# First full kernel for a conditioned attention block and a gated recurrent feed-forward, with hand-written semaphores across five engines

A Trainium2 kernel in raw Bass, reviewed for correctness before it was run.

## The reference

~~~python
import numpy as np
import jax
import jax.numpy as jnp
def _softmax(x, axis=-1):
    return jax.nn.softmax(x, axis=axis)
def _gelu(x):
    return jax.nn.gelu(x, approximate=True)
def _silu(x):
    return jax.nn.silu(x)
def _sigmoid(x):
    return jax.nn.sigmoid(x)
def _layernorm(x, axis=-1, eps=1e-05):
    m = jnp.mean(x, axis=axis, keepdims=True)
    v = jnp.var(x, axis=axis, keepdims=True)
    return (x - m) / jnp.sqrt(v + eps)
def _scatter_add(tgt, idx, src, axis=0):
    return tgt.at[idx].add(src)
def _segment_sum(src, seg, n):
    return jax.ops.segment_sum(src, seg, n)
kernel_name = 'mk_adaln_attn_ffn_d1_seqx_r4_61bf44'
def setup_inputs(seed: int=0):
    np.random.seed(seed)
    _w = jnp.asarray
    def _rec_inputs():
        import jax
        import jax.numpy as jnp
        _rk = jax.random.key(seed)
        x = -0.0003929 + 0.9999 * jax.random.normal(jax.random.fold_in(_rk, 1), (32, 64, 256), jnp.float32)
        _lenS = 64 - jax.random.randint(jax.random.fold_in(_rk, 7), (32,), 0, max(1, 64 // 4) + 1, jnp.int32)
        _lenS2 = 64 - jax.random.randint(jax.random.fold_in(_rk, 8), (32,), 0, max(1, 64 // 4) + 1, jnp.int32)
        itok_B_0_7 = jax.random.randint(jax.random.fold_in(_rk, 11), (32,), 0, 8, jnp.int32)
        itok_B_0_8 = jax.random.randint(jax.random.fold_in(_rk, 12), (32,), 0, 9, jnp.int32)
        return (x, itok_B_0_7, itok_B_0_8)
    x, itok_B_0_7, itok_B_0_8 = _rec_inputs()
    def _L0_cond_setup():
        import jax, jax.numpy as jnp
        import numpy as np
        S, O, H = (8, 256, 256)
        B, N = (32, 128)
        key = jax.random.key(seed)
        k1, k2, k3, k4 = jax.random.split(key, 4)
        x = jax.random.normal(k1, (B, N, H), dtype=jnp.float32)
        subject_id = jax.random.randint(k2, (B,), 0, S)
        wbound = jnp.sqrt(2.0 / 6.0) * jnp.sqrt(3.0 / H)
        weight = jax.random.uniform(k3, (S, O, H), minval=-wbound, maxval=wbound, dtype=jnp.float32)
        bbound = 1.0 / jnp.sqrt(H)
        bias = jax.random.uniform(k4, (S, O), minval=-bbound, maxval=bbound, dtype=jnp.float32)
        return {'x': x, 'subject_id': subject_id, 'weight': weight, 'bias': bias}
    _L0_cond_all = _L0_cond_setup()
    _L0_cond_in = {k: v for k, v in _L0_cond_all.items() if k in ('weight', 'bias')}
    del _L0_cond_all
    def _L0_attn_setup():
        import jax, jax.numpy as jnp
        import numpy as np
        DIM = 256
        N_HEADS = 16
        HEAD_DIM = DIM // N_HEADS
        FREQS = [31.0, 37.0, 41.0, 43.0, 47.0]
        TWO_PI = 2.0 * float(np.pi)
        key = jax.random.key(seed)
        ks = jax.random.split(key, 16)
        B, L = (2, 256)
        s = 0.02
        inp = {'x': jax.random.normal(ks[0], (B, L, DIM), dtype=jnp.float32), 'Wq': jax.random.normal(ks[1], (DIM, DIM), dtype=jnp.float32) * s, 'bq': jnp.zeros((DIM,), dtype=jnp.float32), 'Wk': jax.random.normal(ks[2], (DIM, DIM), dtype=jnp.float32) * s, 'bk': jnp.zeros((DIM,), dtype=jnp.float32), 'Wv': jax.random.normal(ks[3], (DIM, DIM), dtype=jnp.float32) * s, 'bv': jnp.zeros((DIM,), dtype=jnp.float32), 'Wo': jax.random.normal(ks[4], (DIM, DIM), dtype=jnp.float32) * s, 'bo': jnp.zeros((DIM,), dtype=jnp.float32), 'alpha': jax.random.normal(ks[5], (N_HEADS, len(FREQS)), dtype=jnp.float32) * 0.1, 'phi': jax.random.uniform(ks[6], (N_HEADS, len(FREQS)), dtype=jnp.float32) * TWO_PI, 'temperature': jnp.ones((1,), dtype=jnp.float32), 'gamma': jnp.ones((DIM,), dtype=jnp.float32), 'beta': jnp.zeros((DIM,), dtype=jnp.float32)}
        return inp
    _L0_attn_all = _L0_attn_setup()
    _L0_attn_in = {k: v for k, v in _L0_attn_all.items() if k in ('Wq', 'bq', 'Wk', 'bk', 'Wv', 'bv', 'Wo', 'bo', 'alpha', 'phi', 'temperature', 'gamma', 'beta')}
    del _L0_attn_all
    def _L0_cond2_setup():
        import jax, jax.numpy as jnp
        import numpy as np
        LN_EPS = 1e-05
        key = jax.random.key(seed)
        ks = jax.random.split(key, 8)
        B, S, H, A, L = (32, 512, 256, 64, 10)
        return {'hidden_states': jax.random.normal(ks[0], (B, S, H), dtype=jnp.float32), 'language_ids': jax.random.randint(ks[1], (B,), 0, L, dtype=jnp.int64), 'W1': jax.random.normal(ks[2], (L, H, A), dtype=jnp.float32) * (1.0 / np.sqrt(H)), 'b1': jnp.zeros((L, A), dtype=jnp.float32), 'W2': jax.random.normal(ks[3], (L, A, H), dtype=jnp.float32) * (1.0 / np.sqrt(A)), 'b2': jnp.zeros((L, H), dtype=jnp.float32), 'gamma': jnp.ones((L, H), dtype=jnp.float32), 'beta': jnp.zeros((L, H), dtype=jnp.float32)}
    _L0_cond2_all = _L0_cond2_setup()
    _L0_cond2_in = {k: v for k, v in _L0_cond2_all.items() if k in ('W1', 'b1', 'W2', 'b2', 'gamma', 'beta')}
    del _L0_cond2_all
    def _L0_ffn_setup():
        import jax, jax.numpy as jnp
        import numpy as np
        from jax import lax
        T, B, I, M, O = (64, 64, 256, 256, 256)
        def _xavier(key, shape):
            fan_out, fan_in = shape
            limit = float(np.sqrt(6.0 / (fan_in + fan_out)))
            return jax.random.uniform(key, shape, jnp.float32, -limit, limit)
        key = jax.random.key(seed)
        ks = jax.random.split(key, 9)
        x = jax.random.normal(ks[0], (T, B, I), jnp.float32)
        return {'x': x, 'wf': _xavier(ks[1], (M, I)), 'uf': _xavier(ks[2], (M, M)), 'bf': jnp.zeros((M,), jnp.float32), 'wi': _xavier(ks[3], (M, I)), 'ui': _xavier(ks[4], (M, M)), 'bi': jnp.zeros((M,), jnp.float32), 'wc': _xavier(ks[5], (M, I)), 'uc': _xavier(ks[6], (M, M)), 'bc': jnp.zeros((M,), jnp.float32), 'wo': _xavier(ks[7], (O, I)), 'uo': _xavier(ks[8], (O, M)), 'bo': jnp.zeros((O,), jnp.float32), 'in_c': jnp.zeros((M,), jnp.float32)}
    _L0_ffn_all = _L0_ffn_setup()
    _L0_ffn_in = {k: v for k, v in _L0_ffn_all.items() if k in ('wf', 'uf', 'bf', 'wi', 'ui', 'bi', 'wc', 'uc', 'bc', 'wo', 'uo', 'bo', 'in_c')}
    del _L0_ffn_all
    return {'x': x, 'itok_B_0_7': itok_B_0_7, 'itok_B_0_8': itok_B_0_8, 'L0_cond_weight': _L0_cond_in['weight'], 'L0_cond_bias': _L0_cond_in['bias'], 'L0_attn_Wq': _L0_attn_in['Wq'], 'L0_attn_bq': _L0_attn_in['bq'], 'L0_attn_Wk': _L0_attn_in['Wk'], 'L0_attn_bk': _L0_attn_in['bk'], 'L0_attn_Wv': _L0_attn_in['Wv'], 'L0_attn_bv': _L0_attn_in['bv'], 'L0_attn_Wo': _L0_attn_in['Wo'], 'L0_attn_bo': _L0_attn_in['bo'], 'L0_attn_alpha': _L0_attn_in['alpha'], 'L0_attn_phi': _L0_attn_in['phi'], 'L0_attn_temperature': _L0_attn_in['temperature'], 'L0_attn_gamma': _L0_attn_in['gamma'], 'L0_attn_beta': _L0_attn_in['beta'], 'L0_cond2_W1': _L0_cond2_in['W1'], 'L0_cond2_b1': _L0_cond2_in['b1'], 'L0_cond2_W2': _L0_cond2_in['W2'], 'L0_cond2_b2': _L0_cond2_in['b2'], 'L0_cond2_gamma': _L0_cond2_in['gamma'], 'L0_cond2_beta': _L0_cond2_in['beta'], 'L0_ffn_wf': _L0_ffn_in['wf'], 'L0_ffn_uf': _L0_ffn_in['uf'], 'L0_ffn_bf': _L0_ffn_in['bf'], 'L0_ffn_wi': _L0_ffn_in['wi'], 'L0_ffn_ui': _L0_ffn_in['ui'], 'L0_ffn_bi': _L0_ffn_in['bi'], 'L0_ffn_wc': _L0_ffn_in['wc'], 'L0_ffn_uc': _L0_ffn_in['uc'], 'L0_ffn_bc': _L0_ffn_in['bc'], 'L0_ffn_wo': _L0_ffn_in['wo'], 'L0_ffn_uo': _L0_ffn_in['uo'], 'L0_ffn_bo': _L0_ffn_in['bo'], 'L0_ffn_in_c': _L0_ffn_in['in_c']}
def reference(x, itok_B_0_7, itok_B_0_8, L0_cond_weight, L0_cond_bias, L0_attn_Wq, L0_attn_bq, L0_attn_Wk, L0_attn_bk, L0_attn_Wv, L0_attn_bv, L0_attn_Wo, L0_attn_bo, L0_attn_alpha, L0_attn_phi, L0_attn_temperature, L0_attn_gamma, L0_attn_beta, L0_cond2_W1, L0_cond2_b1, L0_cond2_W2, L0_cond2_b2, L0_cond2_gamma, L0_cond2_beta, L0_ffn_wf, L0_ffn_uf, L0_ffn_bf, L0_ffn_wi, L0_ffn_ui, L0_ffn_bi, L0_ffn_wc, L0_ffn_uc, L0_ffn_bc, L0_ffn_wo, L0_ffn_uo, L0_ffn_bo, L0_ffn_in_c):
    import jax
    import jax.numpy as jnp
    def _L0_cond_ref(x, subject_id, weight, bias):
        import jax, jax.numpy as jnp
        import numpy as np
        S, O, H = (8, 256, 256)
        B, N = (32, 128)
        W = weight[subject_id]
        b = bias[subject_id]
        y = jnp.einsum('bnh,boh->bno', x, W) + b[:, None, :]
        return y
    def _L0_attn_ref(x, Wq, bq, Wk, bk, Wv, bv, Wo, bo, alpha, phi, temperature, gamma, beta):
        import jax, jax.numpy as jnp
        import numpy as np
        DIM = 256
        N_HEADS = 16
        HEAD_DIM = DIM // N_HEADS
        FREQS = [31.0, 37.0, 41.0, 43.0, 47.0]
        TWO_PI = 2.0 * float(np.pi)
        B, L, D = x.shape
        H, hd = (N_HEADS, HEAD_DIM)
        q = (x @ Wq.T + bq).reshape(B, L, H, hd).transpose(0, 2, 1, 3)
        k = (x @ Wk.T + bk).reshape(B, L, H, hd).transpose(0, 2, 1, 3)
        v = (x @ Wv.T + bv).reshape(B, L, H, hd).transpose(0, 2, 1, 3)
        sim = jnp.einsum('bhid,bhjd->bhij', q, k) / jnp.sqrt(jnp.asarray(hd, x.dtype))
        temp = jnp.abs(temperature)[0] + 0.1
        sim = sim / temp
        scores = jnp.zeros_like(sim)
        for fi, freq in enumerate(FREQS):
            a = alpha[:, fi][None, :, None, None]
            p = phi[:, fi][None, :, None, None]
            scores = scores + a * jnp.sin(TWO_PI * sim / freq + p)
        w = jax.nn.sigmoid(scores)
        w = w / (jnp.sum(w, axis=-1, keepdims=True) + 1e-10)
        out = jnp.einsum('bhij,bhjd->bhid', w, v)
        out = out.transpose(0, 2, 1, 3).reshape(B, L, D)
        out = out @ Wo.T + bo
        mu = jnp.mean(out, axis=-1, keepdims=True)
        var = jnp.mean(jnp.square(out - mu), axis=-1, keepdims=True)
        return (out - mu) / jnp.sqrt(var + 1e-05) * gamma + beta
    def _L0_cond2_ref(hidden_states, language_ids, W1, b1, W2, b2, gamma, beta):
        import jax, jax.numpy as jnp
        import numpy as np
        LN_EPS = 1e-05
        w1 = W1[language_ids]
        w2 = W2[language_ids]
        h = jnp.einsum('bsh,bha->bsa', hidden_states, w1) + b1[language_ids][:, None, :]
        h = jax.nn.relu(h)
        adapted = jnp.einsum('bsa,bah->bsh', h, w2) + b2[language_ids][:, None, :]
        x = hidden_states + adapted
        mean = jnp.mean(x, axis=-1, keepdims=True)
        var = jnp.mean(jnp.square(x - mean), axis=-1, keepdims=True)
        normed = (x - mean) * jax.lax.rsqrt(var + LN_EPS)
        return normed * gamma[language_ids][:, None, :] + beta[language_ids][:, None, :]
    def _L0_ffn_ref(x, wf, uf, bf, wi, ui, bi, wc, uc, bc, wo, uo, bo, in_c):
        import jax, jax.numpy as jnp
        import numpy as np
        from jax import lax
        T, B, I, M, O = (64, 64, 256, 256, 256)
        def _xavier(key, shape):
            fan_out, fan_in = shape
            limit = float(np.sqrt(6.0 / (fan_in + fan_out)))
            return jax.random.uniform(key, shape, jnp.float32, -limit, limit)
        batch = x.shape[1]
        c0 = jnp.broadcast_to(in_c, (batch, in_c.shape[0]))
        def step(c, xt):
            ft = jax.nn.sigmoid(xt @ wf.T + c @ uf.T + bf)
            it = jax.nn.sigmoid(xt @ wi.T + c @ ui.T + bi)
            gt = jnp.tanh(xt @ wc.T + c @ uc.T + bc)
            c = ft * c + it * gt
            return (c, None)
        c_final, _ = lax.scan(step, c0, x)
        h = jnp.tanh(jnp.einsum('tbi,oi->tbo', x, wo) + c_final @ uo.T + bo)
        return h
    x = x + _L0_attn_ref(_L0_cond_ref(x, itok_B_0_7, L0_cond_weight, L0_cond_bias), L0_attn_Wq, L0_attn_bq, L0_attn_Wk, L0_attn_bk, L0_attn_Wv, L0_attn_bv, L0_attn_Wo, L0_attn_bo, L0_attn_alpha, L0_attn_phi, L0_attn_temperature, L0_attn_gamma, L0_attn_beta)
    x = x + _L0_ffn_ref(_L0_cond2_ref(x, itok_B_0_8, L0_cond2_W1, L0_cond2_b1, L0_cond2_W2, L0_cond2_b2, L0_cond2_gamma, L0_cond2_beta), L0_ffn_wf, L0_ffn_uf, L0_ffn_bf, L0_ffn_wi, L0_ffn_ui, L0_ffn_bi, L0_ffn_wc, L0_ffn_uc, L0_ffn_bc, L0_ffn_wo, L0_ffn_uo, L0_ffn_bo, L0_ffn_in_c)
    return x
_drawn_inputs = setup_inputs
def setup_inputs(seed=0):
    import zlib
    import numpy as np
    out = dict(_drawn_inputs(seed))
    spreads = {'L0_attn_bq': (0.0, 2.0),
     'L0_attn_bk': (0.0, 2.0),
     'L0_attn_bv': (0.0, 0.1),
     'L0_attn_bo': (0.0, 0.1),
     'L0_attn_gamma': (1.0, 0.2),
     'L0_attn_beta': (0.0, 0.1),
     'L0_cond2_b1': (0.0, 0.38),
     'L0_cond2_b2': (0.0, 0.1),
     'L0_cond2_gamma': (1.0, 0.2),
     'L0_cond2_beta': (0.0, 0.1),
     'L0_ffn_bf': (0.0, 0.354),
     'L0_ffn_bi': (0.0, 0.438),
     'L0_ffn_bc': (0.0, 0.1),
     'L0_ffn_bo': (0.0, 0.1),
     'L0_ffn_in_c': (0.0, 2.0)}
    factors = {'L0_attn_Wq': 37.878, 'L0_attn_Wk': 33.647, 'L0_attn_alpha': 25.688, 'L0_attn_phi': 30.087}
    for name, (base, spread) in spreads.items():
        noise = np.random.default_rng([zlib.crc32(name.encode()), seed]).standard_normal(out[name].shape)
        drawn = base * np.exp(spread * noise) if base else spread * noise
        out[name] = jnp.asarray(drawn.astype(out[name].dtype))
    for name, factor in factors.items():
        out[name] = (out[name] * factor).astype(out[name].dtype)
    return out
~~~

## The kernel

A first version; none has passed the check yet.

The kernel handles the 32 sequences in four groups of eight, with features on partitions and tokens along the free axis. Heads are separated by a block-masked copy of q and a zero-padded v, so that full-width matmuls serve sixteen heads of width 16. The sine arguments are reduced to a 20-bit integer phase by a mask before the Sin activation. The recurrence runs inside each group after the second layer norm. The output projection and x1 of all groups stay in SBUF until the final cell state is known, and a short tail then finishes and stores the result.

~~~python
import math
from contextlib import ExitStack
import concourse.bass as bass
from concourse import mybir
P = 128
F32 = mybir.dt.float32
I32 = mybir.dt.int32
ALU = mybir.AluOpType
ACT = mybir.ActivationFunctionType
B, L, D = 32, 64, 256
KC = D // P
H, HD = 16, 16
GB = 8
NG = B // GB
NT = GB * L
BP = GB // 2
HC = H // KC
HQ = H // 4
HN = BP * L
A = 64
NF = 5
FREQS = (31.0, 37.0, 41.0, 43.0, 47.0)
NSUB, NLANG = 8, 10
EPS_LN, EPS_W = 1e-5, 1e-10
GATES = 3
WC_COLS = KC * D + KC
WA_COLS = KC * A + 3 * KC
W2_COLS = D + 1
TURN_BITS = 20
TURN = float(1 << TURN_BITS)
PI_LOW = 3.1415925
ROUND = 1.5 * 2.0 ** 23
TWO_PI_HI = 6.28125
TWO_PI_LO = 2 * math.pi - TWO_PI_HI
C_BQ, C_BK, C_BO, C_GAMMA, C_BETA, C_BOUT = 0, 2, 4, 6, 8, 10
C_TEMP, C_EPS = 12, 13
C_ALPHA = 14
C_PHI = C_ALPHA + H * NF
C_COLS = C_PHI + H * NF
DVE_LINKS = 24
def build(nc, x_in, ids_in, small_in, cond_in, down_in, up_in, wq_in, wk_in, wv_in, bv_in, wo_in,
          gate_w_in, gate_u_in, gate_b_in, c0_in, c0t_in, wout_in, uout_in, eye_in, out):
    with ExitStack() as ctx:
        def sb(name, shape, dt=F32):
            return ctx.enter_context(nc.sbuf_tensor(name, shape, dt))
        def pb(name, shape, dt=F32):
            return ctx.enter_context(nc.psum_tensor(name, shape, dt))
        def sem(name):
            return ctx.enter_context(nc.semaphore(name))
        ids = sb("ids", [1, 2 * B], I32)
        small = sb("small", [P, C_COLS])
        wq = sb("wq", [P, KC, D])
        wk = sb("wk", [P, KC, D])
        wv = sb("wv", [P, KC, D])
        bv = sb("bv", [P, D])
        wo = sb("wo", [P, 2, HQ, D])
        gate_w = sb("gate_w", [P, KC, 2, GATES * P])
        gate_u = sb("gate_u", [P, KC, 2, GATES * P])
        gate_b = sb("gate_b", [P, GATES * P])
        wout = sb("wout", [P, KC, D])
        uout = sb("uout", [P, KC, D])
        eye = sb("eye", [P, P])
        mean_w = sb("mean_w", [P, P])
        pair_ones = sb("pair_ones", [P, 32])
        qs = sb("qs", [P, 4])
        bqs = sb("bqs", [P, KC])
        phase = sb("phase", [P, H * NF])
        turns = sb("turns", [P, H * NF])
        xg = sb("xg", [P, KC, NT])
        wc = sb("wc", [P, GB, WC_COLS])
        wa = sb("wa", [P, GB, WA_COLS])
        w2 = sb("w2", [A, GB, W2_COLS])
        yT = sb("yT", [P, KC, NT])
        qT = sb("qT", [P, KC, NT])
        kT = sb("kT", [P, KC, NT])
        qm = sb("qm", [P, KC, GB, HC, L])
        vz = sb("vz", [P, BP, H, 32])
        sc = sb("sc", [P, H, BP, L])
        ang = sb("ang", [P, 2, NF, HN], I32)
        att = sb("att", [P, BP, HQ, L])
        rden = sb("rden", [P, HQ * L])
        oT = sb("oT", [P, KC, NT])
        sq = sb("sq", [P, KC, NT])
        rstd = sb("rstd", [P, NT])
        x1g = sb("x1g", [P, KC, NT])
        hT = sb("hT", [A, GB, L])
        zT = sb("zT", [P, KC, NT])
        x1_all = sb("x1_all", [P, NG, KC, NT])
        go_all = sb("go_all", [P, NG, KC, NT])
        cst = sb("cst", [P, P])
        cT = sb("cT", [P, KC, L])
        pre = sb("pre", [P, GATES * P])
        gat = sb("gat", [P, GATES * P])
        fc = sb("fc", [P, 2, P])
        hoc = rden[:, 0:KC * L].rearrange("p (c n) -> p c n", c=KC)
        pa = pb("pa", [P, KC, NT])
        pp = pb("pp", [P, KC, NT])
        ps = pb("ps", [P, 2, NT])
        pv = pb("pv", [P, 2, NT])
        const_in, x_in_s, ids_s = sem("const_in"), sem("x_loaded"), sem("ids_loaded")
        setup_pool, setup_dve = sem("setup_pool"), sem("setup_dve")
        wc_free, wc_loaded = sem("wc_free"), sem("wc_loaded")
        wa_free, wa_loaded = sem("wa_free"), sem("wa_loaded")
        x_free = sem("x_free")
        cond_done, y_ready = sem("cond_done"), sem("y_ready")
        q_done, q_ready = sem("q_done"), sem("q_ready")
        qm_loaded = [sem(f"qm_loaded{c}") for c in range(KC)]
        k_done, k_ready = sem("k_done"), sem("k_ready")
        v_done, v_ready = sem("v_done"), sem("v_ready")
        s_done, s_copied = sem("s_done"), sem("s_copied")
        angle_ready, sine_ready = sem("angle_ready"), sem("sine_ready")
        score_sum, score_ready, w_ready = sem("score_sum"), sem("score_ready"), sem("w_ready")
        pv_done, att_ready = sem("pv_done"), sem("att_ready")
        o_done, o_ready = sem("o_done"), sem("o_ready")
        mean_done, dev_ready, sq_ready = sem("mean_done"), sem("dev_ready"), sem("sq_ready")
        var_done, std_ready = sem("var_done"), sem("std_ready")
        x1_ready, x1_kept = sem("x1_ready"), sem("x1_kept")
        down_done, h_ready, up_done, x2_ready = sem("down_done"), sem("h_ready"), sem("up_done"), sem("x2_ready")
        z_ready, go_done, go_kept = sem("z_ready"), sem("go_done"), sem("go_kept")
        gate_done, pre_ready, gate_ready = sem("gate_done"), sem("pre_ready"), sem("gate_ready")
        c_ready, ct_done, ct_ready = sem("c_ready"), sem("ct_done"), sem("ct_ready")
        dve_link, setup_link = sem("dve_link"), sem("setup_link")
        angle_raw, cell = sem("angle_raw"), sem("cell")
        hoc_done, hoc_ready = sem("hoc_done"), sem("hoc_ready")
        tail_sum, tail_tanh, tail_out, stored = sem("tail_sum"), sem("tail_tanh"), sem("tail_out"), sem("stored")
        block = ctx.enter_context(nc.Block())
        N_CONST = 16
        def scal(col):
            return small[:, col:col + 1]
        @block.sync
        def _(sp):
            sp.dma_start(ids[:, :], ids_in).then_inc(ids_s, 16)
            loads = ((small, small_in), (wq, wq_in), (wk, wk_in), (wv, wv_in), (bv, bv_in), (wo, wo_in),
                     (gate_w, gate_w_in), (gate_u, gate_u_in), (gate_b, gate_b_in), (cst, c0_in),
                     (cT, c0t_in), (wout, wout_in), (uout, uout_in), (eye, eye_in))
            for dst, src in loads:
                sp.dma_start(dst[:], src).then_inc(const_in, 16)
            sp.wait_ge(ids_s, 16)
            with sp.Fori(0, NG) as g:
                sp.wait_ge(x_free, g + 1)
                sp.dma_start(xg[:], x_in[bass.ds(g, 1)].rearrange("a p c n -> p (a c) n")).then_inc(x_in_s, 16)
                sp.wait_ge(wc_free, g + 1)
                for b in range(GB):
                    s = sp.value_load(ids[0:1, bass.ds(g * GB + b, 1)], min_val=0, max_val=NSUB - 1)
                    sp.dma_start(wc[:, b, :], cond_in[bass.ds(s, 1)].rearrange("a p n -> p (a n)")).then_inc(wc_loaded, 16)
                sp.wait_ge(wa_free, g + 1)
                for b in range(GB):
                    s = sp.value_load(ids[0:1, bass.ds(g * GB + (B + b), 1)], min_val=0, max_val=NLANG - 1)
                    sp.dma_start(wa[:, b, :], down_in[bass.ds(s, 1)].rearrange("a p n -> p (a n)")).then_inc(wa_loaded, 16)
                    sp.dma_start(w2[:, b, :], up_in[bass.ds(s, 1)].rearrange("a p n -> p (a n)")).then_inc(wa_loaded, 16)
                sp.wait_ge(q_ready, g + 1)
                for c in range(KC):
                    for h in range(HC):
                        r = slice(HD * h, HD * h + HD)
                        sp.dma_start(qm[r, c, :, h, :], qT[r, c, :].rearrange("p (b n) -> p b n", b=GB)).then_inc(qm_loaded[c], 16)
            with sp.Fori(0, NG) as g:
                sp.wait_ge(tail_out, g + 1)
                sp.dma_start(out[bass.ds(g, 1)].rearrange("a p c n -> p (a c) n"),
                             go_all[:, bass.ds(g, 1), :, :].rearrange("p a c n -> p (a c) n")).then_inc(stored, 16)
            sp.wait_ge(stored, 16 * NG)
        @block.gpsimd
        def _(pool):
            pool.memset(vz[:], 0.0).then_inc(setup_pool, 1)
            pool.memset(qm[:], 0.0).then_inc(setup_pool, 1)
            pool.memset(mean_w[:], 1.0 / D).then_inc(setup_pool, 1)
            pool.memset(pair_ones[:], 0.0).then_inc(setup_pool, 1)
            pool.wait_ge(setup_pool, 4)
            pool.memset(pair_ones[0:L, 0:HD], 1.0).then_inc(setup_pool, 1)
            pool.memset(pair_ones[L:P, HD:2 * HD], 1.0).then_inc(setup_pool, 1)
            pool.wait_ge(setup_pool, 6)
            pool.sem_inc(x_free, 1)
            pool.sem_inc(wc_free, 1)
            pool.sem_inc(wa_free, 1)
            with pool.Fori(0, NG) as g:
                pool.wait_ge(x1_ready, g + 1)
                pool.tensor_copy(x1_all[:, bass.ds(g, 1), :, :].rearrange("p a c n -> p (a c n)"),
                                 x1g[:].rearrange("p c n -> p (c n)")).then_inc(x1_kept, 1)
        @block.tensor
        def _(pe):
            pe.wait_ge(const_in, 16 * 14)
            pe.wait_ge(setup_pool, 6)
            with pe.Fori(0, NG) as g:
                pe.wait_ge(x_in_s, g * 16 + 16)
                pe.wait_ge(wc_loaded, g * (16 * GB) + 16 * GB)
                for b in range(GB):
                    for oc in range(KC):
                        for kc in range(KC):
                            mm = pe.matmul(pa[:, oc, b * L:(b + 1) * L], wc[:, b, kc * D + oc * P:kc * D + (oc + 1) * P],
                                           xg[:, kc, b * L:(b + 1) * L], start=(kc == 0), stop=(kc == KC - 1))
                mm.then_inc(cond_done, 1)
                def project(dst, w, src):
                    for oc in range(KC):
                        for kc in range(KC):
                            mm = pe.matmul(dst[:, oc, :], w[:, kc, oc * P:(oc + 1) * P], src[:, kc, :],
                                           start=(kc == 0), stop=(kc == KC - 1))
                    return mm
                pe.wait_ge(y_ready, g + 1)
                project(pp, wq, yT).then_inc(q_done, 1)
                project(pa, wk, yT).then_inc(k_done, 1)
                pe.wait_ge(q_ready, g + 1)
                pvw = pp[:].rearrange("p c (u n) -> p (c u) n", u=2)
                for bp in range(BP):
                    for kc in range(KC):
                        mm = pe.matmul(pvw[:, bp, :], yT[:, kc, bp * P:(bp + 1) * P], wv[:, kc, :],
                                       start=(kc == 0), stop=(kc == KC - 1))
                mm.then_inc(v_done, 1)
                pe.wait_ge(k_ready, g + 1)
                for c in range(KC):
                    pe.wait_ge(qm_loaded[c], g * (16 * HC) + 16 * HC)
                    for bp in range(BP):
                        t = c * BP + bp
                        if t >= 2:
                            pe.wait_ge(s_copied, g * (KC * BP) + (t - 1))
                        for u in range(2):
                            b = 2 * bp + u
                            mm = pe.matmul(ps[u * L:(u + 1) * L, t % 2, :], kT[:, c, b * L:(b + 1) * L],
                                           qm[:, c, b, :, :], start=True, stop=True)
                        mm.then_inc(s_done, 1)
                pe.wait_ge(v_ready, g + 1)
                pe.wait_ge(w_ready, g * KC + KC)
                for bp in range(BP):
                    if bp >= 2:
                        pe.wait_ge(att_ready, g * BP + (bp - 1))
                    for h in range(H):
                        q, m = h // 4, h % 4
                        pe.matmul(pv[32 * m:32 * m + 32, bp % 2, q * L:(q + 1) * L], vz[:, bp, h, :], sc[:, h, bp, :],
                                  start=True, stop=True)
                    for m in range(4):
                        mm = pe.matmul(pv[32 * m:32 * m + 32, bp % 2, HQ * L:2 * HQ * L], pair_ones[:, :],
                                       sc[:, m:H:4, bp, :], start=True, stop=True)
                    mm.then_inc(pv_done, 1)
                pe.wait_ge(att_ready, g * BP + BP)
                for oc in range(KC):
                    po = pa[:, oc, :].rearrange("p (b u n) -> p b u n", u=2, n=L)
                    for u in range(2):
                        for q in range(HQ):
                            mm = pe.matmul(po[:, :, u, :], wo[:, u, q, oc * P:(oc + 1) * P], att[:, :, q, :],
                                           start=(q == 0), stop=(q == HQ - 1))
                mm.then_inc(o_done, 1)
                def average(dst, src):
                    for kc in range(KC):
                        mm = pe.matmul(dst, mean_w[:, :], src[:, kc, :], start=(kc == 0), stop=(kc == KC - 1))
                    return mm
                pe.wait_ge(o_ready, g + 1)
                average(pp[:, 0, :], oT).then_inc(mean_done, 1)
                pe.wait_ge(sq_ready, g * 2 + 1)
                average(pp[:, 1, :], sq).then_inc(var_done, 1)
                pe.wait_ge(x1_ready, g + 1)
                pe.wait_ge(wa_loaded, g * (32 * GB) + 32 * GB)
                for b in range(GB):
                    for kc in range(KC):
                        mm = pe.matmul(pa[0:A, 0, b * L:(b + 1) * L], wa[:, b, kc * A:(kc + 1) * A],
                                       x1g[:, kc, b * L:(b + 1) * L], start=(kc == 0), stop=(kc == KC - 1))
                mm.then_inc(down_done, 1)
                pe.wait_ge(h_ready, g + 1)
                for b in range(GB):
                    for oc in range(KC):
                        mm = pe.matmul(pp[:, oc, b * L:(b + 1) * L], w2[:, b, oc * P:(oc + 1) * P], hT[:, b, :],
                                       start=True, stop=True)
                mm.then_inc(up_done, 1)
                pe.wait_ge(x2_ready, g + 1)
                average(pa[:, 0, :], oT).then_inc(mean_done, 1)
                pe.wait_ge(sq_ready, g * 2 + 2)
                average(pa[:, 1, :], sq).then_inc(var_done, 1)
                pe.wait_ge(z_ready, g + 1)
                project(pp, wout, zT).then_inc(go_done, 1)
                pe.wait_ge(go_kept, g + 1)
                for t in range(GB):
                    for u in range(2):
                        for kc in range(KC):
                            pe.matmul(pv[u * L:(u + 1) * L, 1, 0:GATES * P], zT[:, kc, t * L:(t + 1) * L],
                                      gate_w[:, kc, u, :], start=(kc == 0), stop=False)
                    if t >= 1:
                        pe.wait_ge(ct_ready, g * GB + t)
                    for kc in range(KC):
                        for u in range(2):
                            mm = pe.matmul(pv[u * L:(u + 1) * L, 1, 0:GATES * P], cT[:, kc, :],
                                           gate_u[:, kc, u, :], start=False, stop=(kc == KC - 1))
                    mm.then_inc(gate_done, 1)
                    pe.wait_ge(c_ready, g * GB + (t + 1))
                    pe.transpose(pv[:, 0, 0:P], cst[:, :], eye[:, :]).then_inc(ct_done, 1)
                pe.wait_ge(ct_ready, g * GB + GB)
            for oc in range(KC):
                for kc in range(KC):
                    mm = pe.matmul(pa[:, oc, 0:L], uout[:, kc, oc * P:(oc + 1) * P], cT[:, kc, :],
                                   start=(kc == 0), stop=(kc == KC - 1))
            mm.then_inc(hoc_done, 1)
        @block.scalar
        def _(act):
            act.wait_ge(const_in, 16 * 14)
            act.wait_ge(setup_dve, 1)
            with act.Fori(0, NG) as g:
                act.wait_ge(q_done, g + 1)
                for c in range(KC):
                    op = act.activation(qT[:, c, :], pp[:, c, :], ACT.Identity, scale=qs[:, 0:1], bias=bqs[:, c:c + 1])
                op.then_inc(q_ready, 1)
                act.wait_ge(k_done, g + 1)
                for c in range(KC):
                    op = act.activation(kT[:, c, :], pa[:, c, :], ACT.Identity, bias=scal(C_BK + c))
                op.then_inc(k_ready, 1)
                for t in range(KC * BP):
                    c, bp = t // BP, t % BP
                    act.wait_ge(s_done, g * (KC * BP) + (t + 1))
                    act.activation(sc[:, c * HC:(c + 1) * HC, bp, :], ps[:, t % 2, :].rearrange("p (h n) -> p h n", h=HC),
                                   ACT.Copy).then_inc(s_copied, 1)
                for h in range(H):
                    act.wait_ge(angle_ready, g * H + (h + 1))
                    a = ang[:, h % 2, :, :].rearrange("p f n -> p (f n)")
                    act.activation(a.bitcast(F32), a, ACT.Sin, scale=2 * PI_LOW / TURN, bias=qs[:, 3:4]).then_inc(sine_ready, 1)
                for c in range(KC):
                    act.wait_ge(score_ready, g * H + HC * (c + 1))
                    w = sc[:, c * HC:(c + 1) * HC, :, :].rearrange("p h b n -> p (h b n)")
                    act.activation(w, w, ACT.Sigmoid).then_inc(w_ready, 1)
                act.wait_ge(o_done, g + 1)
                for c in range(KC):
                    op = act.activation(oT[:, c, :], pa[:, c, :], ACT.Identity, bias=scal(C_BO + c))
                op.then_inc(o_ready, 1)
                for n, pvar in enumerate((pp, pa)):
                    act.wait_ge(dev_ready, g * 2 + (n + 1))
                    act.activation(sq[:], oT[:], ACT.Square).then_inc(sq_ready, 1)
                    act.wait_ge(var_done, g * 2 + (n + 1))
                    act.activation(rstd[:, :], pvar[:, 1, :], ACT.Sqrt, bias=scal(C_EPS)).then_inc(std_ready, 1)
                act.wait_ge(go_done, g + 1)
                act.activation(go_all[:, bass.ds(g, 1), :, :].rearrange("p a c n -> p (a c n)"),
                               pp[:].rearrange("p c n -> p (c n)"), ACT.Copy).then_inc(go_kept, 1)
                for t in range(GB):
                    act.wait_ge(pre_ready, g * GB + (t + 1))
                    act.activation(gat[:, 0:2 * P], pre[:, 0:2 * P], ACT.Sigmoid).then_inc(gate_ready, 1)
                    act.activation(gat[:, 2 * P:3 * P], pre[:, 2 * P:3 * P], ACT.Tanh).then_inc(gate_ready, 1)
            act.wait_ge(hoc_done, 1)
            for c in range(KC):
                act.activation(hoc[:, c, :], pa[:, c, 0:L], ACT.Identity, bias=scal(C_BOUT + c)).then_inc(hoc_ready, 1)
            with act.Fori(0, NG) as g:
                act.wait_ge(tail_sum, g * KC + KC)
                go = go_all[:, bass.ds(g, 1), :, :].rearrange("p a c n -> p (a c n)")
                act.activation(go, go, ACT.Tanh).then_inc(tail_tanh, 1)
        @block.vector
        def _(dve):
            dve.wait_ge(const_in, 16 * 14)
            done = [0]
            def step(ins):
                done[0] += 1
                ins.then_inc(setup_link, 1)
                dve.wait_ge(setup_link, done[0])
            step(dve.scalar_tensor_tensor(out=qs[:, 1:2], in0=scal(C_TEMP), scalar=-1.0, in1=scal(C_TEMP), op0=ALU.mult,
                                          op1=ALU.max))
            step(dve.tensor_scalar(qs[:, 1:2], qs[:, 1:2], 0.1, None, ALU.add))
            step(dve.reciprocal(qs[:, 2:3], qs[:, 1:2]))
            step(dve.tensor_scalar(qs[:, 0:1], qs[:, 2:3], 1.0 / math.sqrt(HD), None, ALU.mult))
            step(dve.memset(qs[:, 3:4], -PI_LOW))
            step(dve.tensor_scalar(bqs[:, :], small[:, C_BQ:C_BQ + KC], qs[:, 0:1], None, ALU.mult))
            phi = small[:, C_PHI:C_PHI + H * NF]
            step(dve.tensor_scalar(turns[:, :], phi, 1 / (2 * math.pi), ROUND, ALU.mult, ALU.add))
            step(dve.tensor_scalar(turns[:, :], turns[:, :], ROUND, None, ALU.subtract))
            step(dve.scalar_tensor_tensor(out=phase[:, :], in0=turns[:, :], scalar=-TWO_PI_HI, in1=phi,
                                          op0=ALU.mult, op1=ALU.add))
            step(dve.scalar_tensor_tensor(out=phase[:, :], in0=turns[:, :], scalar=-TWO_PI_LO, in1=phase[:, :],
                                          op0=ALU.mult, op1=ALU.add))
            dve.tensor_scalar(phase[:, :], phase[:, :], TURN / (2 * math.pi), TURN / 2, ALU.mult,
                              ALU.add).then_inc(setup_dve, 1)
            dve.wait_ge(setup_dve, 1)
            dve.wait_ge(setup_pool, 6)
            with dve.Fori(0, NG) as g:
                links = [0]
                def link(ins):
                    links[0] += 1
                    ins.then_inc(dve_link, 1)
                    dve.wait_ge(dve_link, g * DVE_LINKS + links[0])
                def per_batch(tile, col, c=None):
                    return tile[:, :, col:col + 1].to_broadcast([P, GB, L])
                def by_batch(ap):
                    return ap.rearrange("p (b n) -> p b n", b=GB)
                dve.wait_ge(cond_done, g + 1)
                for c in range(KC):
                    op = dve.tensor_tensor(by_batch(yT[:, c, :]), by_batch(pa[:, c, :]), per_batch(wc, KC * D + c), ALU.add)
                op.then_inc(y_ready, 1)
                dve.wait_ge(y_ready, g + 1)
                dve.wait_ge(v_done, g + 1)
                vw = pp[:].rearrange("p c (u h d) -> p (c u) h d", u=2, d=HD)
                for u in range(2):
                    r = slice(u * L, (u + 1) * L)
                    bias = bv[r, :].rearrange("p (o h d) -> p o h d", o=1, d=HD).to_broadcast([L, BP, H, HD])
                    op = dve.tensor_tensor(vz[r, :, :, u * HD:(u + 1) * HD], vw[r], bias, ALU.add)
                op.then_inc(v_ready, 1)
                def head(h):
                    return sc[:, h, :, :].rearrange("p b n -> p (b n)")
                def angle(h, f):
                    dve.tensor_scalar(ang[:, h % 2, f, :], head(h), TURN / FREQS[f],
                                      phase[:, h * NF + f:h * NF + f + 1], ALU.mult, ALU.add).then_inc(angle_raw, 1)
                def wrap(h):
                    dve.wait_ge(angle_raw, g * (H * NF) + NF * (h + 1))
                    a = ang[:, h % 2, :, :].rearrange("p f n -> p (f n)")
                    dve.tensor_scalar(a, a, (1 << TURN_BITS) - 1, None, ALU.bitwise_and).then_inc(angle_ready, 1)
                def add_sine(h, f):
                    amp = scal(C_ALPHA + h * NF + f)
                    sine = ang[:, h % 2, f, :].bitcast(F32)
                    if f == 0:
                        dve.wait_ge(sine_ready, g * H + (h + 1))
                        dve.tensor_scalar(head(h), sine, amp, None, ALU.mult).then_inc(score_sum, 1)
                        return
                    dve.wait_ge(score_sum, g * (H * (NF - 1)) + h * (NF - 1) + f)
                    op = dve.scalar_tensor_tensor(out=head(h), in0=sine, scalar=amp, in1=head(h), op0=ALU.mult, op1=ALU.add)
                    op.then_inc(score_ready if f == NF - 1 else score_sum, 1)
                dve.wait_ge(s_copied, g * (KC * BP) + BP)
                for f in range(NF):
                    angle(0, f)
                wrap(0)
                for h in range(H):
                    if h + 1 == HC:
                        dve.wait_ge(s_copied, g * (KC * BP) + KC * BP)
                    if h >= 1:
                        dve.wait_ge(score_ready, g * H + h)
                    for f in range(NF):
                        if h + 1 < H:
                            angle(h + 1, f)
                    if h + 1 < H:
                        wrap(h + 1)
                    for f in range(NF):
                        add_sine(h, f)
                for bp in range(BP):
                    dve.wait_ge(pv_done, g * BP + (bp + 1))
                    link(dve.tensor_scalar(rden[:, :], pv[:, bp % 2, HQ * L:2 * HQ * L], EPS_W, None, ALU.add))
                    link(dve.reciprocal(rden[:, :], rden[:, :]))
                    dve.tensor_tensor(att[:, bp, :, :].rearrange("p q n -> p (q n)"), pv[:, bp % 2, 0:HQ * L], rden[:, :],
                                      ALU.mult).then_inc(att_ready, 1)
                    dve.wait_ge(att_ready, g * BP + (bp + 1))
                def normalise(n, pm):
                    dve.wait_ge(mean_done, g * 2 + (n + 1))
                    for c in range(KC):
                        op = dve.tensor_tensor(oT[:, c, :], oT[:, c, :], pm[:, 0, :], ALU.subtract)
                        if c == 0:
                            link(op)
                    op.then_inc(dev_ready, 1)
                    dve.wait_ge(dev_ready, g * 2 + (n + 1))
                    dve.wait_ge(std_ready, g * 2 + (n + 1))
                    link(dve.reciprocal(rstd[:, :], rstd[:, :]))
                dve.wait_ge(o_ready, g + 1)
                normalise(0, pp)
                for c in range(KC):
                    link(dve.scalar_tensor_tensor(out=oT[:, c, :], in0=oT[:, c, :], scalar=scal(C_GAMMA + c), in1=rstd[:, :],
                                                  op0=ALU.mult, op1=ALU.mult))
                for c in range(KC):
                    op = dve.scalar_tensor_tensor(out=x1g[:, c, :], in0=oT[:, c, :], scalar=scal(C_BETA + c),
                                                  in1=xg[:, c, :], op0=ALU.add, op1=ALU.add)
                    if c == 0:
                        link(op)
                op.then_inc(x1_ready, 1)
                dve.wait_ge(x1_ready, g + 1)
                dve.wait_ge(down_done, g + 1)
                link(dve.tensor_tensor(hT[:], by_batch(pa[0:A, 0, :]), w2[:, :, D:D + 1].to_broadcast([A, GB, L]), ALU.add))
                dve.tensor_scalar(hT[:], hT[:], 0.0, None, ALU.max).then_inc(h_ready, 1)
                dve.wait_ge(up_done, g + 1)
                for c in range(KC):
                    link(dve.tensor_tensor(oT[:, c, :], x1g[:, c, :], pp[:, c, :], ALU.add))
                for c in range(KC):
                    op = dve.tensor_tensor(by_batch(oT[:, c, :]), by_batch(oT[:, c, :]), per_batch(wa, KC * A + c), ALU.add)
                    if c == 0:
                        link(op)
                op.then_inc(x2_ready, 1)
                dve.wait_ge(x2_ready, g + 1)
                normalise(1, pa)
                for c in range(KC):
                    link(dve.tensor_tensor(oT[:, c, :], oT[:, c, :], rstd[:, :], ALU.mult))
                for c in range(KC):
                    link(dve.tensor_tensor(by_batch(oT[:, c, :]), by_batch(oT[:, c, :]), per_batch(wa, KC * A + KC + c), ALU.mult))
                for c in range(KC):
                    op = dve.tensor_tensor(by_batch(zT[:, c, :]), by_batch(oT[:, c, :]), per_batch(wa, KC * A + 2 * KC + c), ALU.add)
                    if c == 0:
                        link(op)
                op.then_inc(z_ready, 1)
                dve.wait_ge(z_ready, g + 1)
                dve.wait_ge(x1_kept, g + 1)
                dve.sem_inc(wa_free, 1)
                dve.sem_inc(wc_free, 1)
                dve.sem_inc(x_free, 1)
                for t in range(GB):
                    dve.wait_ge(gate_done, g * GB + (t + 1))
                    dve.tensor_tensor(pre[:, :], pv[:, 1, 0:GATES * P], gate_b[:, :], ALU.add).then_inc(pre_ready, 1)
                    dve.wait_ge(gate_ready, g * (2 * GB) + (2 * t + 1))
                    dve.tensor_tensor(fc[:, 0, :], gat[:, 0:P], cst[:, :], ALU.mult).then_inc(cell, 1)
                    dve.wait_ge(gate_ready, g * (2 * GB) + (2 * t + 2))
                    dve.tensor_tensor(fc[:, 1, :], gat[:, P:2 * P], gat[:, 2 * P:3 * P], ALU.mult).then_inc(cell, 1)
                    dve.wait_ge(cell, g * (2 * GB) + (2 * t + 2))
                    dve.tensor_tensor(cst[:, :], fc[:, 0, :], fc[:, 1, :], ALU.add).then_inc(c_ready, 1)
                    dve.wait_ge(ct_done, g * GB + (t + 1))
                    dve.tensor_copy(cT[:].rearrange("p c n -> p (c n)"), pv[:, 0, 0:P]).then_inc(ct_ready, 1)
                assert links[0] == DVE_LINKS, links[0]
            dve.wait_ge(hoc_ready, KC)
            with dve.Fori(0, NG) as g:
                for c in range(KC):
                    go = go_all[:, bass.ds(g, 1), c, :].rearrange("p a (t n) -> p (a t) n", n=L)
                    dve.tensor_tensor(go, go, hoc[:, c:c + 1, :].to_broadcast([P, GB, L]), ALU.add).then_inc(tail_sum, 1)
                dve.wait_ge(tail_tanh, g + 1)
                go = go_all[:, bass.ds(g, 1), :, :].rearrange("p a c n -> p (a c n)")
                x1 = x1_all[:, bass.ds(g, 1), :, :].rearrange("p a c n -> p (a c n)")
                dve.tensor_tensor(go, go, x1, ALU.add).then_inc(tail_out, 1)
_OUT = (NG, P, KC, NT)
def kernel(**inputs):
    import numpy as np
    import concourse.bacc as bacc
    from concourse.bass_utils import run_bass_kernel_spmd
    a = {k: np.asarray(v) for k, v in inputs.items()}
    def chunked(w):
        o, i = w.shape
        return w.T.reshape(i // P, P, o).transpose(1, 0, 2)
    def cols(v):
        return v.reshape(KC, P).T
    x = a["x"].reshape(NG, NT, KC, P).transpose(0, 3, 2, 1)
    ids = np.concatenate([a["itok_B_0_7"], a["itok_B_0_8"]]).reshape(1, 2 * B)
    rows = np.concatenate([a["L0_attn_temperature"], np.full(1, EPS_LN, np.float32), a["L0_attn_alpha"].reshape(-1),
                           a["L0_attn_phi"].reshape(-1)])
    small = np.concatenate([cols(a["L0_attn_bq"]), cols(a["L0_attn_bk"]), cols(a["L0_attn_bo"]), cols(a["L0_attn_gamma"]),
                            cols(a["L0_attn_beta"]), cols(a["L0_ffn_bo"]), np.broadcast_to(rows, (P, rows.size))], axis=1)
    cond = a["L0_cond_weight"].transpose(0, 2, 1).reshape(NSUB, KC, P, D).transpose(0, 2, 1, 3).reshape(NSUB, P, KC * D)
    cond = np.concatenate([cond, a["L0_cond_bias"].reshape(NSUB, KC, P).transpose(0, 2, 1)], axis=2)
    down = a["L0_cond2_W1"].reshape(NLANG, KC, P, A).transpose(0, 2, 1, 3).reshape(NLANG, P, KC * A)
    down = np.concatenate([down] + [a["L0_cond2_" + n].reshape(NLANG, KC, P).transpose(0, 2, 1) for n in ("b2", "gamma", "beta")], axis=2)
    up = np.concatenate([a["L0_cond2_W2"], a["L0_cond2_b1"][:, :, None]], axis=2)
    wo_t = a["L0_attn_Wo"].T.reshape(HQ, 4, HD, D).transpose(1, 2, 0, 3)
    wo = np.zeros((4, 2, HD, 2, HQ, D), np.float32)
    for u in range(2):
        wo[:, u, :, u] = wo_t
    wo = wo.reshape(P, 2, HQ, D)
    def gate_cols(ws):
        w = np.stack([chunked(w).reshape(P, KC, 2, P) for w in ws], axis=3)
        return w.reshape(P, KC, 2, GATES * P)
    gate_b = np.stack([a["L0_ffn_" + n].reshape(2, P) for n in ("bf", "bi", "bc")], axis=1).reshape(2, 1, GATES * P)
    arrays = {
        "x": x, "ids": ids, "small": small, "cond": cond, "down": down, "up": up,
        "wq": chunked(a["L0_attn_Wq"]), "wk": chunked(a["L0_attn_Wk"]), "wv": chunked(a["L0_attn_Wv"]),
        "bv": np.broadcast_to(a["L0_attn_bv"], (P, D)), "wo": wo,
        "gate_w": gate_cols([a["L0_ffn_" + n] for n in ("wf", "wi", "wc")]),
        "gate_u": gate_cols([a["L0_ffn_" + n] for n in ("uf", "ui", "uc")]),
        "gate_b": np.broadcast_to(gate_b, (2, L, GATES * P)).reshape(P, GATES * P),
        "c0": np.broadcast_to(a["L0_ffn_in_c"].reshape(2, 1, P), (2, L, P)).reshape(P, P),
        "c0t": np.broadcast_to(cols(a["L0_ffn_in_c"])[:, :, None], (P, KC, L)),
        "wout": chunked(a["L0_ffn_wo"]), "uout": chunked(a["L0_ffn_uo"]), "eye": np.eye(P, dtype=np.float32),
    }
    nc = bacc.Bacc("TRN2", target_bir_lowering=False, num_devices=1)
    feeds, args = {}, []
    for name, v in arrays.items():
        v = np.ascontiguousarray(v)
        feeds[f"in_{name}"] = v
        args.append(nc.dram_tensor(f"in_{name}", v.shape, mybir.dt.from_np(v.dtype), kind="ExternalInput").ap())
    args.append(nc.dram_tensor("out_t", _OUT, F32, kind="ExternalOutput").ap())
    build(nc, *args)
    r = run_bass_kernel_spmd(nc, [feeds], core_ids=[0])
    got = r.results[0]["out_t"]
    return got.transpose(0, 3, 2, 1).reshape(B, L, D)
~~~

## The check

The check is the build for the chip, then a run in the instruction-level simulator with its race detector on. The run must end, and the outputs must be finite and agree with the reference within bounds. The ways it can end:

A. it passes
B. a data race: two accesses to the same memory (SBUF, PSUM or DRAM) that nothing orders, a PSUM bank conflict among them
C. a semaphore race: a wait that different increments can meet, or an increment or clear that is not ordered with a wait and can change what the wait sees
D. deadlock or hang: instructions wait on each other for ever, whether the build finds the cycle, the simulator stops, or the run times out
E. NaN or inf turns up in an output or on the way
F. wrong values: finite, but they differ from the reference by more than the check allows
G. a read of memory that was never written or still holds another tile's data, or an access out of bounds
H. the build refuses the kernel: no space, an operand or instruction that the hardware rules do not allow, or a check of the builder such as low-precision accumulation
I. the chip stops the program with an error

## The review, before the run

**Space.** PSUM is `pa`, `pp`, `ps` and `pv` at two banks each, exactly eight. The SBUF tensors add up to 212,464 bytes per partition. The Trainium skill's SBUF page leaves about 208 KiB (212,992 bytes) after the descriptor scratch. The margin is a few hundred bytes, about 50 fewer if each tensor is padded to 32 bytes. It fits, with `hoc` laid over `rden`, but narrowly.

**Loads.** There are 14 constant loads and every wait is `16 * 14`; `N_CONST` is unused. `wc_loaded` gains 128 per trip and `wa_loaded` 256, and each wait asks for the whole sum. Loads of the next trip start only after DVE's `sem_inc`, which follows `z_ready` and `x1_kept`, so PE and DVE have finished with `xg`, `wc`, `wa` and `w2`. Pool's first increment precedes DVE's through `x1_kept`.

**qm and qT.** The memset precedes the DMAs through `x_free`. Each half has its own `qm_loaded[c]`, with 8 DMAs and a wait at `g*128+128`. ACT's next write to `qT` follows a PE `q_done` issued after both of those waits.

**PSUM reuse.**
- `ps`: `s_copied >= 8g + t - 1` means copy t-2 is done. Safe.
- `pv`: `att_ready` for bp-2 guards the bank.
- `pp`: `q_ready`, `v_ready`, `x1_ready` through `h_ready`, `x2_ready` and `go_kept` separate its uses.
- `pa`: `y_ready`, `k_ready`, `o_ready`, `h_ready` and `z_ready` do the same.
- Gates use `pv` bank 1 and the transpose bank 0. DVE's copy to `cT` can overlap PE only in the other bank.

**Accumulation flags.** The u=0 and u=1 gate groups are open together in one bank, but they write partitions 0–63 and 64–127. The Trainium skill's PSUM page makes `first_mm` clear bits per bank and written quadrant, so neither clears the other. In the `wo` matmuls u=0 finishes before u=1 starts.

**Same-engine hazards on DVE.** `angle(h+1)` rewrites the `ang` half read by `add_sine(h-1)`; `score_ready >= 16g+h` covers it. Across trips `pv_done` covers it. `score_sum` gains 64 per trip, `angle_raw` 80, `cell` 16 and `gate_ready` 16, all matching the waits. `link` is called 8+4+2+1+1+2+1+2+2+1 = 24 times, equal to `DVE_LINKS`.

**Recurrence.** `cst` is rewritten after both `cell` increments. `ct_done` shows that the transpose has read it before the next step. `cT` is rewritten only after `gate_done`. PE ends each trip on `ct_ready`.

**Deadlock.** No cycle was found. SP issues the group loads before waiting for `q_ready`, and ACT's copies do not wait on DVE's angles.

**Layouts.** Head h=4q+m sits at partitions 32m+16u+d in `att` and in `wo`. `sc[:, m:H:4, bp, :]` gives the matching denominator. Gate, bias and state arrays agree on u as the hidden half. `cond`, `down` and `up` columns match their offsets.

**Uninitialised reads.** `qm`, `vz` and `pair_ones` are cleared in full. All 512 columns of each `pv` bank are written before the division.

**Numerics.** Scores near 350 give about 11 turns, or 1.2e7 units, under 2^24. The mask wraps negatives by two's complement. The Sin input stays within ±`PI_LOW`, and the half-turn offset cancels the bias. The denominator is a sum of sigmoids, so it is positive.

**Least trust.** The build deserves the least. The SBUF margin is thin. Size-1 axes are merged in `"a p n -> p (a n)"`. Matmuls pair a flat output with a two-axis moving operand, `ps[..., t % 2, :]` against `qm[:, c, b, :, :]`. `bitwise_and` takes a Python integer immediate, which must reach the engine as raw bits. Nothing shown contradicts these forms.

A 0.65, B 0.06, C 0.03, D 0.03, E 0.02, F 0.07, G 0.03, H 0.10, I 0.01

Forecast: A

## The result

The version passed the check.

## Why

The only evidence is one run with its race detector on, and it passed. No variant with a wait left out is shown, so every "would break" below is read from the code and not run.

**Input buffers reused across groups.** SP refills `xg`, `wc`, `wa` and `w2` behind `x_free`, `wc_free` and `wa_free`. Pool gives the first unit, then DVE gives one per trip after `dve.wait_ge(z_ready, g + 1)` and `dve.wait_ge(x1_kept, g + 1)`. `z_ready` comes after DVE's last use of `wa`, and PE's matmuls on these buffers must finish before DVE can get there. `x1_kept` comes from a Pool instruction placed after Pool's own increments, so the two sources of each semaphore cannot change places. Moving all three of DVE's increments ahead of the second norm would let a DMA replace gamma and beta while DVE reads them (not run). Moving `dve.sem_inc(wa_free, 1)` alone would not, because SP waits for `x_free` and `wc_free` before it reaches the `wa` loads.

**`ang`, two halves for sixteen heads.** `angle(h + 1, f)` writes the half that `add_sine(h - 1, f)` read. `dve.wait_ge(score_ready, g * H + h)` stands between them and shows that the last sum of head h-1 has finished. That sum followed ACT's `sine_ready` for the same head, so ACT is done with the half too. The counts close: four `score_sum` and one `score_ready` per head, 64 and 16 per trip. Waiting for one head fewer would leave the last of those writes with no wait after the last read of that half (not run).

**Recurrence.** For each step t after the first of a trip, PE runs the `gate_w` part into `pv` bank 1 before it waits for the new `cT`. That is safe because PE has already passed `pe.wait_ge(c_ready, g * GB + (t + 1))` of the step before, and DVE reads bank 1 into `pre` earlier than it signals `c_ready`. The transpose goes to bank 0, and between two writes of `cst` DVE waits for `ct_done`. PE also ends each trip on `pe.wait_ge(ct_ready, g * GB + GB)`. Without that line, the `uout` matmuls after the last trip would read `cT` with no wait on DVE's last copy into it (not run).

**Written bits.** The two halves of the gate sums are open together in bank 1, but they write partitions 0–63 and 64–127, which are different quadrants. In the output projection the halves share partitions and differ only in columns, so the loop order matters: `for u` encloses `for q`, and u=0 is finished before u=1 starts. With the loops exchanged, the `start` of u=1 would clear the bits of u=0, and the next product of u=0 would overwrite its partial sum (not run).

**Masked heads.** `qm` and `vz` are zeroed once, and each trip rewrites only the same nonzero blocks. Each half of `qm` has its own semaphore, and the wait asks for all eight loads, 128 per trip.

**Numbers.** The mask brings the phase under 2^20, exact in fp32. The half turn in `phase` cancels the bias `-PI_LOW`, and the Sin argument stays within ±`PI_LOW`.

**Space.** The tensors need 212,464 bytes per partition against about 212,992, and the build took them.

The evidence does not settle how far the outputs were from the bounds, which of the many waits are needed, or whether other seeds reach larger scores.

## On a chip

The Trainium skill's page "ScalarE: Activation LUTs" says that results come from fitted tables and that Sqrt has a loose budget. Nothing shown gives a chip run or a time.

## The review in hindsight

The forecast was right. What decided it was the walk over reused buffers with named waits and counts: 24 `link` calls against `DVE_LINKS`, `score_sum` at 64 per trip, `wc_loaded` at 128 and `wa_loaded` at 256. The quadrant argument for the open gate groups and the loop-order argument for the `wo` matmuls ruled out two errors.

The SBUF sum was also worth doing by hand, since a margin of a few hundred bytes could not be judged by eye. Placing the least trust in the build was reasonable: the operand forms listed there could not be confirmed from the code alone, and the run accepted them.

One step was thinner than the rest. "Scores near 350" is stated without a derivation, though the exactness below 2^24 units rests on it. The conclusion is not fragile: just past 2^24, fp32 spacing is two units, a tiny part of a turn of 2^20 units, so a somewhat larger score would cost little accuracy.

## What to carry to other kernels

In a kernel with hand-written semaphores, list each buffer that a loop reuses and name the wait that shows the last reader has finished, then check the counts per trip. Where one semaphore has two sources and a wait asks for less than the whole sum, find the wait that forces their order. Where two accumulation groups that each begin with a `start` share a PSUM bank, check that they write different quadrants or that one finishes before the other starts.
